# A change to a kernel

A Trainium2 kernel in raw Bass. Each change is traced through the code before it is run; then its result is given, and at the end why.

## The kernel

This version passes the check below. Parts that the changes do not touch are left out, as marked.

~~~python
from contextlib import ExitStack
import concourse.bass as bass
from concourse import mybir
F32 = mybir.dt.float32
I32 = mybir.dt.int32
BF16 = mybir.dt.bfloat16
U32 = mybir.dt.uint32
F32R = mybir.dt.float32r
ALU = mybir.AluOpType
ACT = mybir.ActivationFunctionType
AX = mybir.AxisListType
P = 128
BIG = 1.0e30
EPS = 1e-5
SLOPE = 0.2
def build(nc, x, src, dst, gW, att_src, att_dst, g_bias, gW_res, ln1_g, ln1_b, ln2_g, ln2_b,
          f_w1, f_b1, f_w2, f_b2, Wr, br, ln_g, ln_b, W1, b1, W2, b2, out):
    N, D = x.shape
    HEADS, HD = att_src.shape
    HID = f_w1.shape[1]
    E = Wr.shape[1]
    KC = D // P
    MC = HID // P
    NT = -(-N // P)
    NB = -(-NT // 4)
    EB = 256
    NEB = dst.shape[0] // EB
    WIN = NT + 1
    GS = 8
    NG = -(-(NEB + NT - 1) // GS)
    NSTEP = NG * GS
    NK = -(-NSTEP // P)
    GT = 2 * GS
    HC = HD + 1
    AGG = HEADS * HC
    ROW = AGG + HEADS
    WROW = ROW + HEADS
    last_rows = N - (NT - 1) * P
    SLOT = 2 * P
    NS = (2 * N + E * (SLOT - 1)) // SLOT
    CAP = -(-N // SLOT) * SLOT + SLOT
# ... lines 42 to 44 left out
    NGB = 4
    ctx = ExitStack()
    with ctx:
        pe, dve, act, pool, sp = nc.tensor, nc.vector, nc.scalar, nc.gpsimd, nc.sync
        def sem(name):
            return ctx.enter_context(nc.semaphore(name))
        def dram(name, shape, dt=F32):
            return nc.dram_tensor(name, shape, dt, kind="Internal").ap()
        def cut(tensor, offset, *shape):
            size = 1
            for d in shape:
                size *= d
            names = "abcd"[:len(shape)]
            return tensor[:, offset:offset + size].rearrange(
                f"p ({' '.join(names)}) -> p {' '.join(names)}", **{n: d for n, d in zip(names, shape)})
# ... lines 60 to 70 left out
        WSZ = KC * HID
        PIECE = 512
        NPIECE = 2 * WSZ // PIECE
        split_w = dram("split_w", [E + 1, 2, 2, P, WSZ])
        bank = [ctx.enter_context(nc.psum_tensor(f"bank{i}", [P, 512], F32)) for i in range(8)]
        def keep(name, shape, dt=F32):
            return ctx.enter_context(nc.sbuf_tensor(name, shape, dt))
        ident = keep("ident", [P, P])
# ... lines 79 to 81 left out
        ones = keep("ones", [P, P])
# ... lines 83 to 95 left out
        win = cut(win_mem, 0, WIN, WROW)
        early = ExitStack()
        def sb1(name, shape, dt=F32):
            return early.enter_context(nc.sbuf_tensor(name, shape, dt))
# ... lines 100 to 106 left out
        gath = [part(i * GT * ROW, GT, ROW) for i in range(NGB)]
        onehot = [part(OH0 + i * GT * P, GT, P) for i in range(2)]
        onehot16 = [half_part(OT0 + i * GT * P // 2) for i in range(2)]
# ... lines 110 to 154 left out
        seg_new = [sb1(f"seg_new{i}", [HEADS * GS, EB]) for i in range(2)]
        seg_last = [sb1(f"seg_last{i}", [HEADS * GS, EB]) for i in range(2)]
        seg_max = sb1("seg_max", [HEADS * GS, EB])
        asrc = sb1("asrc", [P, 2, GS, HEADS])
        cand = sb1("cand", [P, 2, GS, 3, HEADS + 1], BF16)
        cand_rest = sb1("cand_rest", [P, 2, GS, HEADS])
        old = sb1("old", [P, GS, 2 * HEADS])
        newm = sb1("newm", [P, GS, HEADS])
        found, running = sb1("found", [P, HEADS, GS + 1]), sb1("running", [P, HEADS, GS + 1])
        topm, reset_wide = sb1("topm", [P, GS, HEADS]), sb1("reset_wide", [P, HEADS, GS + 1])
# ... lines 165 to 176 stand in the diff
        SBUF_END = 229344
        table_at = [SBUF_END]
# ... lines 179 to 187 left out
        slot_i = sb4("slot_i", [1, 3, NS], I32)
# ... lines 189 to 191 left out
        def sb2(name, shape, dt=F32):
            return middle.enter_context(nc.sbuf_tensor(name, shape, dt))
        BUF = GT * ROW
# ... lines 195 to 224 left out
        both = sb2("both", [P, 4, E], BF16)
# ... lines 226 to 231 left out
        middle.close()
        late = ExitStack()
# ... lines 234 to 243 stand in the diff
        b2_b = cut(win_mem, 0, E, D)
        expert_mem = sb3("expert_mem", [P, 6 * XROW + 6 * D + 4 * SLOT + 2 * KC * SLOT])
        xin = [cut(expert_mem, i * 2 * XROW, SLOT // SQ, KC * SQ) for i in range(3)]
        xmeta = [cut(expert_mem, i * 2 * XROW + 2 * D, 2, 1 + E) for i in range(3)]
        o = 6 * XROW
        yout = [cut(expert_mem, o + i * 2 * D, 2, D) for i in range(3)]
# ... lines 250 to 259 left out
        pool_const, dve_const, dve_step, act_step, pool_step = (
            sem(n) for n in ("pool_const", "dve_const", "dve_step", "act_step", "pool_step"))
# ... lines 262 to 277 left out
        gathered = [sem(f"gathered{i}") for i in range(NGB)]
        seg_loaded = [sem(f"seg_loaded{i}") for i in range(2)]
        oh_ready, oht_ready, oh_wide = sem("oh_ready"), sem("oht_ready"), sem("oh_wide")
        oht_step = sem("oht_step")
        places_loaded = [sem(f"places_loaded{i}") for i in range(2)]
        asrc_ready, asrc_turned = sem("asrc_ready"), sem("asrc_turned")
        scanned, masked = sem("scanned"), sem("masked")
        cand_turned, cand_high, cand_left, cand_middle, cand_split = (
            sem(n) for n in ("cand_turned", "cand_high", "cand_left", "cand_middle", "cand_split"))
        maxima_made, maxima_read = sem("maxima_made"), sem("maxima_read")
        scale_taken, parts_ready = sem("scale_taken"), sem("parts_ready")
        edge_vals, scored, weights_ready, weighted = sem("edge_vals"), sem("scored"), sem("weights_ready"), sem("weighted")
        summed, added = sem("summed"), sem("added")
# ... lines 291 to 343 left out
        def step(ins):
            ins.then_inc(dve_step, 1)
            dve_steps[0] += 1
            return dve_steps[0]
# ... lines 348 to 488 left out
        COLS = (7, 8, 10)
# ... lines 490 to 515 left out
        def prep_pe(i):
# ... lines 517 to 528 left out
            if i in COLS:
# ... lines 530 to 533 left out
                at = COLS.index(i)
# ... lines 535 to 542 left out
        def prep_dve(i):
# ... lines 544 to 595 left out
            if i == 6:
# ... lines 597 to 603 left out
                dve.tensor_copy(rows_p, rows_d[:, :, 1:EB + 1]).then_inc(places_made, 1)
# ... lines 605 to 607 left out
                dve.tensor_scalar(rows_n, rows_n, -BIG, None, ALU.mult).then_inc(new_ready, 1)
            if i in COLS:
                target = (src_col, dst_col, last_col)[COLS.index(i)]
                for j in range(2):
                    dve.wait_ge(cols_turned, 2 * COLS.index(i) + j + 1)
                    dve.tensor_copy(target[:, :, j], bank[5 + j][:, 0:NK * P]).then_inc(cols_copied, 1)
# ... lines 614 to 618 left out
        b_asrc, b_cand = bank[0], bank[0]
        EW, MW = 3 * 2 * HEADS, 3 * (HEADS + 1)
        E_CUT = 512 // EW
        edge_banks = ((bank[1], 0, 0, E_CUT), (bank[7], 0, E_CUT, GT))
        MS0 = (GT - E_CUT) * EW
        assert MS0 + GS * MW <= 512
        b_ms = bank[7][:, MS0:MS0 + GS * MW]
# ... lines 626 to 635 stand in the diff
        LATE = [(3 * QUART + k, 3 * QUART + k + 1) for k in range(QUART)]
        PIECES_M = [(0, QUART), (QUART, 2 * QUART), (2 * QUART, 3 * QUART)] + LATE
        NM = len(PIECES_M)
        def piece_of(t):
            return next(m for m, (a, z) in enumerate(PIECES_M) if a <= t < z)
# ... lines 641 to 643 left out
        def pieces_of(g):
            return range(N_PIECES * g // (NG - 2), N_PIECES * (g + 1) // (NG - 2)) if 0 <= g < NG - 2 else range(0)
# ... lines 646 to 648 left out
        def load_piece(i):
            e, which, q = piece_at(i)
            columns = (HID, D)[which]
            whole, part = (1, columns // PIECE) if columns >= PIECE else (PIECE // columns, 1)
            at, width = q // part * whole, min(columns, PIECE)
            if i >= 2:
                sp.wait_ge(piece_low, i - 1)
            sp.dma_start(piece_full[i % 2][:, :].rearrange("p (k c) -> p k c", k=whole),
                         W_pieces[which][e][:, at:at + whole, q % part * width:(q % part + 1) * width]).then_inc(piece_loaded[i % 2], 16)
        def store_piece(i):
            e, which, q = piece_at(i)
# ... lines 660 to 667 left out
        def high_piece(i):
            act.wait_ge(piece_loaded[i % 2], 16 * (i // 2 + 1))
            if i >= 2:
                act.wait_ge(piece_stored[i % 2], 32 * (i // 2))
                act.wait_ge(piece_low, i - 1)
            act.copy(piece_hi[i % 2][:, :], piece_full[i % 2][:, :]).then_inc(piece_high, 1)
        def low_piece(i):
            dve.wait_ge(piece_high, i + 1)
            if i >= 2:
                dve.wait_ge(piece_stored[i % 2], 32 * (i // 2))
            low(dve, piece_lo[i % 2][:, :], piece_full[i % 2][:, :], piece_hi[i % 2][:, :]).then_inc(piece_low, 1)
# ... lines 679 to 748 left out
        def residual_product(w):
            pe.wait_ge(xn_loaded[w % 2], 16 * (w // 2 + 1))
            if w >= 1:
                pe.wait_ge(res_kept, w)
            if w == 0:
                pe.wait_ge(res_consts, 16 * (KC + 1))
            for k in range(KC):
                pe.matmul(b_res, xn_in[w % 2][:, k * P:(k + 1) * P], Wres[:, k, :], start=(k == 0), stop=False)
            pe.matmul(b_res, ones[0:1, :], bias_row[0:1, :], start=False, stop=True).then_inc(res_made, 1)
        def keep_residual(w):
# ... lines 759 to 761 left out
            act.copy(res_out[w % 2][:, :], b_res).then_inc(res_kept, 1)
        def edges_act():
            words = {}
            def window(g, k):
                if g not in words:
                    words[g] = act.value_load(win_word[0:1, g:g + 1], min_val=0, max_val=(1 << 27) - 1)
                w = words[g] & 63
                if k:
                    w = w + ((words[g] >> (3 + 3 * k)) & 7)
                return nc.s_assert_within(w, 0, WIN - 1, skip_runtime_bounds_check_because="a step's window is at most WIN - 1")
            def read_old(g):
                if g >= 1:
                    act.wait_ge(scale_taken, g)
                act.copy(reset_wide[:, :, 1:GS + 1], reset[:, g, :].unsqueeze(1).to_broadcast([P, HEADS, GS]))
                for k in range(GS):
                    ins = act.copy(old[:, k, :], win[:, window(g, k), AGG:WROW])
                ins.then_inc(old_read, 1)
            act.wait_ge(h_kept, NT)
            act.wait_ge(resets_kept, 1)
            act.wait_ge(cols_copied, 2 * 3)
            act.wait_ge(new_ready, 1)
            act.wait_ge(steps_stored, 32)
# ... lines 784 to 789 stand in the diff
                    if n >= 1:
                        act.wait_ge(asrc_turned, n)
                    act.copy(asrc[:, :, :, :], gb[:, :, :, AGG:ROW].rearrange("p k j h -> p j k h")).then_inc(asrc_ready, 1)
                    o16 = onehot16[n % 2]
                    if n >= 2:
                        act.wait_ge(maxima_made, n - 1)
                        act.wait_ge(oh_wide, n - 1)
                    for t in range(GT):
                        k = n * GS + t // 2
                        ins = act.activation(o16[:, t, :], iota16[:, :], ACT.Abs, scale=-1.0, bias=dst_col[:, k, t % 2:t % 2 + 1])
# ... lines 800 to 839 stand in the diff
            pe.wait_ge(h_kept, NT)
            pe.wait_ge(xnT_ready, KC * NB)
            pe.wait_ge(dve_const, 3)
# ... lines 843 to 859 stand in the diff
                    if g >= 1:
                        pe.wait_ge(scored, g)
                    for t in range(GT):
                        ins = pe.matmul(edge_bank(t), onehot_t[g % 2][:, t, :], parts[:, t // 2, :, :].rearrange("p i c -> p (i c)"),
# ... lines 864 to 873 stand in the diff
                    pe.wait_ge(cand_split, n + 1)
                    if n >= 1:
                        pe.wait_ge(maxima_read, n)
                    if g >= 0:
                        pe.wait_ge(scored, g + 1)
# ... lines 879 to 883 left out
        def sum_step(g, k):
            at = g * GS + k
            pe.wait_ge(weighted, NM * g + piece_of(2 * k + 1) + 1)
            pe.wait_ge(oh_wide, g + 1)
            if at >= 3:
                pe.wait_ge(added, at - 2)
            for j in range(2):
                ins = pe.matmul(bank[4 + at % 3][:, 0:AGG], onehot[g % 2][:, 2 * k + j, :], gath[g % NGB][:, 2 * k + j, 0:AGG],
                                start=(j == 0), stop=(j == 1))
            ins.then_inc(summed, 1)
        def edges_dve():
            words = {}
            def window(g, k):
                if g not in words:
                    words[g] = dve.value_load(win_word[0:1, g:g + 1], min_val=0, max_val=(1 << 27) - 1)
                w = words[g] & 63
                if k:
                    w = w + ((words[g] >> (3 + 3 * k)) & 7)
                return nc.s_assert_within(w, 0, WIN - 1, skip_runtime_bounds_check_because="a step's window is at most WIN - 1")
            def node_chain(g):
# ... lines 904 to 929 left out
                if g >= 1:
                    dve.wait_ge(edge_vals, g)
# ... lines 932 to 934 left out
                step(dve.tensor_tensor(newm[:, :, :], topm[:, :, :], nodeval[:, :, 0:HEADS], ALU.add))
                t = step(dve.tensor_tensor(old[:, :, 0:HEADS], old[:, :, 0:HEADS], nodeval[:, :, 0:HEADS], ALU.add))
                yield
                dve.wait_ge(dve_step, t)
                step(dve.scalar_tensor_tensor(nodeval[:, :, HEADS:2 * HEADS], newm[:, :, :], SLOPE, newm[:, :, :], ALU.mult, ALU.max))
                t = step(dve.scalar_tensor_tensor(shift0[:, :, :], old[:, :, 0:HEADS], SLOPE, old[:, :, 0:HEADS], ALU.mult, ALU.max))
# ... lines 941 to 949 stand in the diff
                yield
                dve.wait_ge(dve_step, t)
                t = step(dve.tensor_copy(parts[:, :, 1, :], rest[:, :, :]))
                yield
                dve.wait_ge(dve_step, t)
                dve.tensor_tensor(parts[:, :, 2, :], rest[:, :, :], parts[:, :, 1, :], ALU.subtract).then_inc(parts_ready, 1)
            def messages(g, m):
                first_, end = PIECES_M[m]
# ... lines 958 to 1031 stand in the diff
        res_loaded, rows_loaded, x1_written, dispatched = (
            [sem(f"{n}{i}") for i in range(2)] for n in ("res_loaded", "rows_loaded", "x1_written", "dispatched"))
# ... lines 1034 to 1036 left out
        res_used, merged, out_turned, outT_ready, out_split, base_ready = (
            sem(n) for n in ("res_used", "merged", "out_turned", "outT_ready", "out_split", "base_ready"))
        hid_made, hid_ready, hid_low, ff_made, x1_ready = (
            sem(n) for n in ("hid_made", "hid_ready", "hid_low", "ff_made", "x1_ready"))
        z_ready, z_used, z_turned, zT_ready = sem("z_ready"), sem("z_used"), sem("z_turned"), sem("zT_ready")
        logits_made, logits_read, probs_shifted, probs_ready = (
            sem(n) for n in ("logits_made", "logits_read", "probs_shifted", "probs_ready"))
# ... lines 1044 to 1049 stand in the diff
        def z_bank(b, k):
            return bank[(4 if b < NB - 2 else 0) + k]
# ... lines 1052 to 1075 left out
        def layer_sp():
            pieces_stored(sp, N_PIECES)
            sp.wait_ge(summed, GS * (NG - 3))
            for i, to in enumerate((fw1_hi, fw1_lo)):
                sp.dma_start(to.rearrange("p a b -> p (a b)").bitcast(F32), split_w[E, 0, i, :, :]).then_inc(w1_loaded, 16)
            sp.wait_ge(summed, GS * (NG - 2))
            for i, to in enumerate((fw2_hi, fw2_lo)):
                sp.dma_start(to.rearrange("p a b -> p (a b)").bitcast(F32), split_w[E, 1, i, :, :]).then_inc(w2_loaded, 16)
            sp.wait_ge(summed, GS * (NG - 1))
            sp.dma_start(g2_row, ln2_g.unsqueeze(0).to_broadcast([P, D])).then_inc(layer_vectors, 16)
# ... lines 1086 to 1088 left out
            sp.wait_ge(added, GS * NG)
            sp.dma_start(cst, f_b2.unsqueeze(0).to_broadcast([P, D])).then_inc(layer_vectors, 16)
            sp.dma_start(ln2_b_row, ln2_b.unsqueeze(0).to_broadcast([P, D])).then_inc(layer_vectors, 16)
            sp.wait_ge(filling_ready, 1)
            sp.dma_start(out[NT * P:, :].rearrange("(p i) c -> p i c", i=2), filling[:, :, 0:D]).then_inc(filled_sp, 16)
            sp.dma_start(expert_rows[E * CAP:, :].rearrange("(p i) c -> p i c", i=2), filling[:, :, :]).then_inc(filled_sp, 16)
            for b in range(-2, NB):
                if 2 <= b + 4 < NB:
                    load_residual(b + 4)
                if 2 <= b + 2 < NB:
# ... lines 1099 to 1106 stand in the diff
                sp.wait_ge(res_used, b - 1)
            if b == 0:
                sp.wait_ge(residual_written[0], 16 * ((NT + 1) // 2))
                sp.wait_ge(residual_written[1], 16 * (NT // 2))
            sp.dma_start(res_in[i][:, 0:n, :], residual[batch_rows(b), :].rearrange("(t p) d -> p t d", p=P)).then_inc(res_loaded[i], 16)
        def load_rows(b):
            n, i = batch_tiles(b), b % 2
            if b >= 2:
                sp.wait_ge(base_ready, b - 1)
# ... lines 1116 to 1119 left out
            if n > 1:
                sp.dma_start(x_in[i][:, 0:n - 1, :], x[tiles_before(b) * P:(NT - 1) * P, :].rearrange("(t p) d -> p t d", p=P)).then_inc(rows_loaded[i], 16)
            sp.dma_start(x_in[i][0:last_rows, n - 1, :], x[(NT - 1) * P:N, :]).then_inc(rows_loaded[i], 16)
        def row_loads(b):
            return 16 * (b // 2 + 1) + (16 if b == NB - 1 and batch_tiles(b) > 1 else 0)
        def layer_act():
            act.wait_ge(small_loaded, 16 * n_small)
            act.wait_ge(added, GS * NG)
# ... lines 1128 to 1161 left out
        def norm_z(b, i):
            first_, end = z_parts(b)[i]
# ... lines 1164 to 1167 left out
            for j in range(first_, end):
                ins = act.activation(zrow[:, j, :], rows[b % 4][:, j, :], ACT.Identity,
                                     scale=z_rs[:, 0, j:j + 1], bias=z_nm[:, 0, j:j + 1])
# ... lines 1171 to 1189 left out
        def norm_merged(b):
            _, _, rstd = norm_bufs[0]
# ... lines 1192 to 1196 left out
        def norm_rows(b):
            for j in range(batch_tiles(b)):
                ins = act.activation(win[:, tiles_before(b) + j, 0:D].rearrange("p (a k i) -> p k a i", k=KC, i=SQ),
                                     rows[b % 4][:, j, :].rearrange("p (k a i) -> p k a i", k=KC, i=SQ), ACT.Identity,
                                     scale=z_rs[:, 1, j:j + 1], bias=z_nm[:, 1, j:j + 1])
# ... lines 1202 to 1331 left out
        def layer_dve_program():
# ... lines 1333 to 1471 left out
            for b in range(-2, NB + 1):
# ... lines 1473 to 1515 left out
                            gates_rows(b - 1)
                if b == NB - 1:
# ... lines 1518 to 1525 stand in the diff
        par_ready, tok_taken, slot_turned, slot_scaled, slot_low = (
            sem(n) for n in ("par_ready", "tok_taken", "slot_turned", "slot_scaled", "slot_low"))
        ehid_made, gelu_done, ehid_low_done = (sem(n) for n in ("ehid_made", "gelu_done", "ehid_low_done"))
        y_made, y_read, y_ready = sem("y_made"), sem("y_read"), sem("y_ready")
        def layer_ended(eng):
# ... lines 1531 to 1533 left out
            eng.wait_ge(base_ready, NB)
            eng.wait_ge(hid_low, MC * NB)
            eng.wait_ge(merged, NB)
            eng.wait_ge(ff_made, NT)
# ... lines 1538 to 1546 left out
        def experts_sp():
            sp.wait_ge(slots_ready, 1)
            for e in range(1, E, 2):
                at = sp.value_load(fill_at[0:1, e:e + 1], min_val=0, max_val=E * CAP)
                sp.dma_start(expert_rows[bass.ds(at, SLOT), :].rearrange("(p i) c -> p i c", i=2), filling[:, :, :]).then_inc(filled_sp, 16)
# ... lines 1552 to 1554 left out
                sp.wait_ge(piece_stored[i], 32 * ((N_PIECES + 1 - i) // 2))
            expert, row, changed = {}, {}, {}
# ... lines 1557 to 1577 stand in the diff
            pick(0)
            load_w1(0)
# ... lines 1580 to 1582 left out
            for j in range(NS + 3):
                if 1 <= j < NS:
                    pick(j)
                if j < NS:
                    if j >= 3:
                        sp.wait_ge(slot_turned, j - 2)
                        sp.wait_ge(tok_taken, j - 2)
                    for a in range(P // SQ):
# ... lines 1591 to 1602 stand in the diff
                dve.wait_ge(dve_step, step(ins))
            cnt, slots, upto = [per_exp[:, i, :] for i in range(3)]
            slots_i = per_exp[:, 3, :].bitcast(I32)
            sj, se, ss, su, sr = [slot_f[:, i, :] for i in range(5)]
            dve.tensor_copy(fill_at[:, :], filled[0:1, :]).then_inc(slots_ready, 1)
            v(dve.tensor_scalar(cnt, iota_row[:, 0:E], float(CAP), None, ALU.mult))
# ... lines 1609 to 1621 left out
            v(dve.tensor_scalar(sr, sr, float(SLOT), None, ALU.mult))
            v(dve.scalar_tensor_tensor(sr, se, float(CAP), sr, ALU.mult, ALU.add))
            v(dve.tensor_scalar(ss, su, -1.0, 1.0, ALU.mult, ALU.add))
            v(dve.tensor_tensor(sr, sr, ss, ALU.mult))
            v(dve.scalar_tensor_tensor(sr, su, float(E * CAP), sr, ALU.mult, ALU.add))
# ... lines 1627 to 1632 stand in the diff
            expert = {}
            def take(j):
                e = expert[j] = dve.value_load(slot_i[0:1, 0, j:j + 1], min_val=0, max_val=E - 1)
# ... lines 1636 to 1645 left out
                dve.tensor_copy(slot_gate[:, j % NTB, :].unsqueeze(2), xmeta[j % 3][:, :, bass.ds(e + 1, 1)]).then_inc(tok_taken, 1)
# ... lines 1647 to 1669 left out
            for j in range(NS + 3):
                jt, jf, js = j - 1, j - 2, j - 3
# ... lines 1672 to 1682 left out
        def experts_act():
            act.wait_ge(slots_ready, 1)
            for e in range(0, E, 2):
                at = act.value_load(fill_at[0:1, e:e + 1], min_val=0, max_val=E * CAP)
                act.dma_start(expert_rows[bass.ds(at, SLOT), :].rearrange("(p i) c -> p i c", i=2), filling[:, :, :]).then_inc(filled_act, 16)
            layer_ended(act)
            def scale_rows(j):
# ... lines 1690 to 1696 left out
                for k in range(KC):
                    for d in (xin_full[:, k, :], xin_hi[i][:, k, :]):
                        ins = act.activation(d.rearrange("p (b j) -> p b j", j=SQ), xin_turned[:, :, k, :], ACT.Identity,
                                             scale=par[j % 3][:, k:k + 1], bias=par[j % 3][:, KC + k:KC + k + 1])
                ins.then_inc(slot_scaled, 1)
            for j in range(NS + 2):
                jt, jf = j - 1, j - 2
                for m in range(MC):
                    if 0 <= jf < NS:
                        at = (MC // 2) * jf + m // 2
# ... lines 1707 to 1709 left out
                        if jf >= 2 and m == 0:
                            act.wait_ge(y_made, 2 * (jf - 1))
# ... lines 1712 to 1716 left out
        def experts_pool():
            layer_ended(pool)
            for js in range(NS):
                pool.wait_ge(y_ready, 2 * js + 2)
                if js >= 1:
                    pool.wait_ge(slot_added, 32 * js)
# ... lines 1723 to 1726 left out
        def experts_pe():
            layer_ended(pe)
            for j in range(NS + 3):
                jf, js = j - 2, j - 3
# ... lines 1731 to 1737 stand in the diff
                            pe.wait_ge(gelu_done, at - 3)
                        for k in range(KC):
                            ins = split_product(bank[1 + m % 4][:, 0:SLOT], [w[i][:, k, m * P:(m + 1) * P] for w in (w1_hi, w1_lo)],
                                                [a[i][:, k, :] for a in (xin_hi, xin_lo)], k == 0, k == KC - 1)
                        ins.then_inc(ehid_made, 1)
# ... lines 1743 to 1749 stand in the diff
                        for m in range(MC):
                            ins = split_product(bank[5 + t][:, 0:D], [h[i][:, m, t * P:(t + 1) * P] for h in (ehid_hi, ehid_lo)],
                                                [w[i][:, m, :] for w in (w2_hi, w2_lo)], m == 0, m == MC - 1)
# ... lines 1753 to 1805 left out
~~~

## The check

Each version is built for the chip and then run in the instruction-level simulator with its race detector on. The run must end, and the outputs must be finite and agree with the reference within bounds. A version can fail by a data race, a semaphore race, a deadlock, NaN or inf, wrong values, a read of memory that it has not written, or a refusal by the build. The simulator fills memory that was never written with NaN and refuses most reads of bytes that still belong to an earlier tile. The race detector takes semaphore waits and drains, with what follows from them, as order. Queue order serves between TensorE's matmuls and transposes, except in the row-tile case below; on another engine it does not order a compute instruction's write after an earlier compute instruction's read, whatever the distance. It also counts as data races, when nothing orders them, two engines on one PSUM bank and 32-partition quadrant, reads included; two matmuls from different row tiles of one tiling mode into one bank and quadrant; and two Pool instructions in which different Q7 cores both read or both write the same 16 partitions, the cores being counted from each operand's start partition. A wait on an engine's compute instruction covers its earlier compute instructions. Most reads of SBUF or PSUM bytes last written under another tensor's name are refused, padding included.

## Change 1, to the kernel above

~~~diff
--- before.py
+++ after.py
@@ -165,12 +165,12 @@
         nodeval = sb1("nodeval", [P, GS, 2 * HEADS])
         parts = sb1("parts", [P, GS, 3, 2 * HEADS], BF16)
         edge_sum = sb1("edge_sum", [P, GT, 2 * HEADS])
-        max_sum = sb1("max_sum", [P, GS, HEADS + 1])
         rest = sb1("rest", [P, GS, 2 * HEADS])
-        shift0 = sb1("shift0", [P, GS, HEADS])
+        max_sum = rest[:, :, 0:HEADS + 1]
+        shift0 = topm
         absent = sb1("absent", [P, GS])
-        exponent = sb1("exponent", [P, GT + GS, HEADS])
-        score, scale_arg = exponent[:, 0:GT, :], exponent[:, GT:GT + GS, :]
+        exponent = [sb1(f"exponent{i}", [P, GT + GS, HEADS]) for i in range(2)]
+        wgt, scale = [e[:, 0:GT, :] for e in exponent], [e[:, GT:GT + GS, :] for e in exponent]
         piece_full = [sb1(f"piece_full{i}", [P, PIECE]) for i in range(2)]
         piece_hi, piece_lo = ([sb1(f"piece_{n}{i}", [P, PIECE], F32R) for i in range(2)] for n in ("hi", "lo"))
         early.close()
@@ -234,10 +234,12 @@
         def sb3(name, shape, dt=F32):
             return late.enter_context(nc.sbuf_tensor(name, shape, dt))
         NTB = 6
-        eround = sb3("expert_rounded", [P, 8 * WSZ + 4 * MC * SLOT + 4 * KC * SLOT], F32R)
-        w1_hi, w1_lo = [[cut(eround, (2 * s_ + i) * WSZ, KC, HID) for i in range(2)] for s_ in range(2)]
-        w2_hi, w2_lo = [[cut(eround, (4 + 2 * s_ + i) * WSZ, MC, D) for i in range(2)] for s_ in range(2)]
-        o = 8 * WSZ
+        WEIGHTS = 4 * BUF
+        eround = sb3("expert_rounded", [P, WEIGHTS + 4 * MC * SLOT + 4 * KC * SLOT], F32R)
+        w1_hi, w1_lo = [[cut(eround, at + i * WSZ, KC, HID) for at in (BUF, 0)] for i in range(2)]
+        w2_hi, w2_lo = [[cut(eround, at + i * WSZ, MC, D) for at in (3 * BUF, 2 * BUF)] for i in range(2)]
+        assert 2 * WSZ <= BUF
+        o = WEIGHTS
         ehid_hi, ehid_lo = [[cut(eround, o + (2 * s_ + i) * MC * SLOT, MC, SLOT) for i in range(2)] for s_ in range(2)]
         o += 4 * MC * SLOT
         xin_hi, xin_lo = [[cut(eround, o + (2 * s_ + i) * KC * SLOT, KC, SLOT) for i in range(2)] for s_ in range(2)]
@@ -626,10 +628,9 @@
         def edge_bank(t):
             b, o_, first_, _ = edge_banks[0 if t < E_CUT else 1]
             return b[:, o_ + (t - first_) * EW:o_ + (t - first_ + 1) * EW]
-        b_exp = bank[2][:, 0:(GT + GS) * HEADS].rearrange("p (t h) -> p t h", h=HEADS)
-        wgt, scale = b_exp[:, 0:GT, :], b_exp[:, GT:GT + GS, :]
         b_res = bank[3][:, 0:D]
         assert NT < NG
+        EARLY, MIDST = 2, 5
         n_small = 1 + KC + 3 + 3 * E
         n_table = 16 * NB
         QUART = GT // 4
@@ -784,6 +785,11 @@
             act.wait_ge(place_rows_stored, 16)
             for g in range(-1, NG + 1):
                 n = g + 1
+                if 0 <= g < NG:
+                    act.wait_ge(oh_ready, g + 1)
+                    if g >= 2:
+                        act.wait_ge(summed, GS * (g - 2) + GS)
+                    act.copy(onehot[g % 2], onehot16[g % 2]).then_inc(oh_wide, 1)
                 if n < NG:
                     gb = gath[n % NGB].rearrange("p (k j) c -> p k j c", j=2)
                     act.wait_ge(gathered[n % NGB], 16 * GT * (n // NGB + 1))
@@ -800,40 +806,31 @@
                     ins.then_inc(act_step, 1)
                     act.wait_ge(act_step, n + 1)
                     act.activation(o16, o16, ACT.Relu, scale=-1.0, bias=ones[:, 0:1]).then_inc(oh_ready, 1)
+                    read_old(n)
                     oht = onehot_t[n % 2].rearrange("p t n -> p (t n)")
                     act.wait_ge(places_loaded[n % 2], 16 * (n // 2 + 1))
                     act.activation(oht, oht, ACT.Abs, scale=-1.0, bias=iota_col[:, 0:1]).then_inc(oht_step, 1)
-                    for i in pieces_of(n):
-                        high_piece(i)
-                    act.wait_ge(oht_step, n + 1)
-                    act.activation(oht, oht, ACT.Relu, scale=-1.0, bias=ones[:, 0:1]).then_inc(oht_ready, 1)
                 if 0 <= g - 1 < NT:
                     keep_residual(g - 1)
                 if n < NG:
-                    values = b_cand[:, EB:EB + P].rearrange("p (j k h) -> p j k h", j=2, k=GS)
                     if n >= 1:
                         act.wait_ge(maxima_made, n)
                     act.copy(cand[:, :, :, 0, HEADS:HEADS + 1],
                              last_col[:, n * GS:(n + 1) * GS, :].rearrange("p k j -> p j k").unsqueeze(3))
-                    act.wait_ge(cand_turned, n + 1)
-                    act.copy(cand[:, :, :, 0, 0:HEADS], values).then_inc(cand_high, 1)
                 if 0 <= g < NG:
                     act.wait_ge(scale_taken, g + 1)
                     act.wait_ge(scored, g + 1)
-                    if g >= 1:
-                        act.wait_ge(weighted, NM * g)
-                        act.wait_ge(added, GS * g)
-                    act.activation(b_exp, exponent[:, :, :], ACT.Exp).then_inc(weights_ready, 1)
+                    act.activation(exponent[g % 2][:, :, :], exponent[g % 2][:, :, :], ACT.Exp).then_inc(weights_ready, 1)
                 if n < NG:
+                    values = b_cand[:, EB:EB + P].rearrange("p (j k h) -> p j k h", j=2, k=GS)
+                    act.wait_ge(cand_turned, n + 1)
+                    act.copy(cand[:, :, :, 0, 0:HEADS], values).then_inc(cand_high, 1)
+                    for i in pieces_of(n):
+                        high_piece(i)
                     act.wait_ge(cand_left, n + 1)
                     act.copy(cand[:, :, :, 1, 0:HEADS], cand_rest[:, :, :, :]).then_inc(cand_middle, 1)
-                if 0 <= g < NG:
-                    act.wait_ge(oh_ready, g + 1)
-                    if g >= 2:
-                        act.wait_ge(summed, GS * (g - 2) + GS)
-                    act.copy(onehot[g % 2], onehot16[g % 2]).then_inc(oh_wide, 1)
-                if n < NG:
-                    read_old(n)
+                    act.wait_ge(oht_step, n + 1)
+                    act.activation(oht, oht, ACT.Relu, scale=-1.0, bias=ones[:, 0:1]).then_inc(oht_ready, 1)
         def edges_pe():
             pe.wait_ge(edge_setup, 1)
             pe.wait_ge(cols_copied, 2 * 3)
@@ -843,17 +840,10 @@
             for g in range(-1, NG + 1):
                 n = g + 1
                 if g >= 1:
-                    for k in range(GS):
+                    for k in range(EARLY, MIDST):
                         sum_step(g - 1, k)
-                        if k == 1 and g - 1 < NT:
-                            residual_product(g - 1)
-                if n < NG:
-                    pe.wait_ge(asrc_ready, n + 1)
-                    if n >= 1:
-                        pe.wait_ge(cand_left, n)
-                    for j in range(2):
-                        ins = pe.transpose(b_asrc[0:HEADS * GS, j * P:(j + 1) * P], asrc[:, j, :, :].rearrange("p k h -> p (k h)"), ident[:, :])
-                    ins.then_inc(asrc_turned, 1)
+                    if g - 1 < NT:
+                        residual_product(g - 1)
                 if 0 <= g < NG:
                     pe.wait_ge(parts_ready, g + 1)
                     pe.wait_ge(oht_ready, g + 1)
@@ -864,10 +854,23 @@
                                         start=True, stop=True)
                     ins.then_inc(edge_vals, 1)
                 if n < NG:
+                    pe.wait_ge(asrc_ready, n + 1)
+                    if n >= 1:
+                        pe.wait_ge(cand_left, n)
+                    for j in range(2):
+                        ins = pe.transpose(b_asrc[0:HEADS * GS, j * P:(j + 1) * P], asrc[:, j, :, :].rearrange("p k h -> p (k h)"), ident[:, :])
+                    ins.then_inc(asrc_turned, 1)
+                if g >= 1:
+                    for k in range(MIDST, GS):
+                        sum_step(g - 1, k)
+                if n < NG:
                     pe.wait_ge(masked, n + 1)
                     for j in range(2):
                         ins = pe.transpose(b_cand[:, EB + j * 64:EB + (j + 1) * 64], seg_max[:, j * P:(j + 1) * P], ident[0:64, 0:64])
                     ins.then_inc(cand_turned, 1)
+                if 0 <= g < NG:
+                    for k in range(EARLY):
+                        sum_step(g, k)
                 if n < NG:
                     o16 = onehot16[n % 2]
                     pe.wait_ge(oh_ready, n + 1)
@@ -941,9 +944,9 @@
                 yield
                 dve.wait_ge(dve_step, t)
                 t = step(dve.tensor_copy(parts[:, :, 0, :], nodeval[:, :, :]))
-                if g >= 1:
-                    dve.wait_ge(weights_ready, g)
-                dve.tensor_tensor(scale_arg, shift0[:, :, :], nodeval[:, :, HEADS:2 * HEADS], ALU.subtract).then_inc(scale_taken, 1)
+                if g >= 2:
+                    dve.wait_ge(weights_ready, g - 1)
+                dve.tensor_tensor(scale[g % 2], shift0[:, :, :], nodeval[:, :, HEADS:2 * HEADS], ALU.subtract).then_inc(scale_taken, 1)
                 yield
                 dve.wait_ge(dve_step, t)
                 t = step(dve.tensor_tensor(rest[:, :, :], nodeval[:, :, :], parts[:, :, 0, :], ALU.subtract))
@@ -958,74 +961,85 @@
                 r = slice(first_, end)
                 rows_ = gath[g % NGB][:, r, 0:AGG].rearrange("p t (h c) -> p t h c", c=HC)
                 dve.wait_ge(weights_ready, g + 1)
-                dve.tensor_tensor(rows_, rows_, wgt[:, r, :].unsqueeze(3).to_broadcast([P, end - first_, HEADS, HC]), ALU.mult).then_inc(weighted, 1)
+                dve.tensor_tensor(rows_, rows_, wgt[g % 2][:, r, :].unsqueeze(3).to_broadcast([P, end - first_, HEADS, HC]), ALU.mult).then_inc(weighted, 1)
             dve.memset(cand[:, :, :, 1:3, HEADS:HEADS + 1], 0.0).then_inc(edge_setup, 1)
             step(dve.memset(reset_wide[:, :, 0:1], -BIG))
             step(dve.memset(found[:, :, 0:1], -BIG))
             dve.wait_ge(table_written, n_table)
             dve.wait_ge(steps_stored, 32)
             dve.wait_ge(dve_step, dve_steps[0])
+            def add_sums(p, k, small):
+                at = p * GS + k
+                acc = win[:, window(p, k), 0:AGG]
+                acc_h = acc.rearrange("p (h c) -> p h c", c=HC)
+                dve.wait_ge(weights_ready, p + 1)
+                if at:
+                    dve.wait_ge(added, at)
+                t_scaled = step(dve.tensor_tensor(acc_h, acc_h, scale[p % 2][:, k, :].unsqueeze(2).to_broadcast([P, HEADS, HC]), ALU.mult))
+                next(small, None)
+                dve.wait_ge(dve_step, t_scaled)
+                dve.wait_ge(summed, at + 1)
+                dve.tensor_tensor(acc, acc, bank[4 + at % 3][:, 0:AGG], ALU.add).then_inc(added, 1)
+                next(small, None)
+            def scores(g):
+                gb = gath[g % NGB]
+                ev = edge_sum[:, :, :]
+                dve.wait_ge(edge_vals, g + 1)
+                for b, o_, first_, end in edge_banks:
+                    t = step(dve.tensor_reduce(ev[:, first_:end, :], b[:, o_:o_ + (end - first_) * EW].rearrange(
+                        "p (t i c) -> p t c i", i=3, c=2 * HEADS), AX.X, ALU.add))
+                dve.wait_ge(dve_step, t)
+                dve.wait_ge(gathered[g % NGB], 16 * GT * (g // NGB + 1))
+                score = wgt[g % 2]
+                t = step(dve.tensor_tensor(score[:, :, :], gb[:, :, AGG:ROW], ev[:, :, 0:HEADS], ALU.add))
+                dve.wait_ge(dve_step, t)
+                t = step(dve.scalar_tensor_tensor(score[:, :, :], score[:, :, :], SLOPE, score[:, :, :], ALU.mult, ALU.max))
+                dve.wait_ge(dve_step, t)
+                dve.tensor_tensor(score[:, :, :], score[:, :, :], ev[:, :, HEADS:16], ALU.subtract).then_inc(scored, 1)
+            def segment_maxima(n):
+                dve.wait_ge(asrc_turned, n + 1)
+                dve.wait_ge(seg_loaded[n % 2], 32 * (n // 2 + 1))
+                if n >= 1:
+                    dve.wait_ge(cand_turned, n)
+                dve.tensor_tensor_scan(seg_max[:, :], seg_new[n % 2][:, :], b_asrc[0:HEADS * GS, 0:EB], -BIG, ALU.add, ALU.max).then_inc(scanned, 1)
+                dve.wait_ge(scanned, n + 1)
+                dve.tensor_tensor(seg_max[:, :], seg_max[:, :], seg_last[n % 2][:, :], ALU.mult).then_inc(masked, 1)
             for g in range(-1, NG + 1):
                 n = g + 1
-                if g >= 0:
-                    small = node_chain(g) if g < NG else iter(())
-                    next(small, None)
-                    for k in range(GS if g >= 1 else 0):
-                        p, at = g - 1, (g - 1) * GS + k
+                small = node_chain(g) if 0 <= g < NG else iter(())
+                next(small, None)
+                if g >= 1:
+                    for k in range(MIDST):
                         if k < QUART:
-                            messages(p, 3 + k)
+                            messages(g - 1, 3 + k)
                             next(small, None)
-                        w = window(p, k)
-                        acc = win[:, w, 0:AGG]
-                        acc_h = acc.rearrange("p (h c) -> p h c", c=HC)
-                        dve.wait_ge(weights_ready, p + 1)
-                        if at:
-                            dve.wait_ge(added, at)
-                        t_scaled = step(dve.tensor_tensor(acc_h, acc_h, scale[:, k, :].unsqueeze(2).to_broadcast([P, HEADS, HC]), ALU.mult))
-                        next(small, None)
-                        dve.wait_ge(dve_step, t_scaled)
-                        dve.wait_ge(summed, at + 1)
-                        dve.tensor_tensor(acc, acc, bank[4 + at % 3][:, 0:AGG], ALU.add).then_inc(added, 1)
-                        next(small, None)
-                    for _ in small:
-                        pass
+                        add_sums(g - 1, k, small)
+                for _ in small:
+                    pass
+                if 0 <= g < NG:
+                    scores(g)
+                if g >= 1:
+                    add_sums(g - 1, 5, iter(()))
                 if n < NG:
-                    for i in pieces_of(n):
-                        low_piece(i)
-                    dve.wait_ge(asrc_turned, n + 1)
-                    dve.wait_ge(seg_loaded[n % 2], 32 * (n // 2 + 1))
-                    if n >= 1:
-                        dve.wait_ge(cand_turned, n)
-                    dve.tensor_tensor_scan(seg_max[:, :], seg_new[n % 2][:, :], b_asrc[0:HEADS * GS, 0:EB], -BIG, ALU.add, ALU.max).then_inc(scanned, 1)
-                    dve.wait_ge(scanned, n + 1)
-                    dve.tensor_tensor(seg_max[:, :], seg_max[:, :], seg_last[n % 2][:, :], ALU.mult).then_inc(masked, 1)
+                    segment_maxima(n)
                 if 0 <= g < NG:
-                    gb = gath[g % NGB]
-                    ev = edge_sum[:, :, :]
-                    dve.wait_ge(edge_vals, g + 1)
-                    for b, o_, first_, end in edge_banks:
-                        t = step(dve.tensor_reduce(ev[:, first_:end, :], b[:, o_:o_ + (end - first_) * EW].rearrange(
-                            "p (t i c) -> p t c i", i=3, c=2 * HEADS), AX.X, ALU.add))
-                    dve.wait_ge(dve_step, t)
-                    dve.wait_ge(gathered[g % NGB], 16 * GT * (g // NGB + 1))
-                    if g >= 1:
-                        dve.wait_ge(weights_ready, g)
-                    t = step(dve.tensor_tensor(score[:, :, :], gb[:, :, AGG:ROW], ev[:, :, 0:HEADS], ALU.add))
-                    dve.wait_ge(dve_step, t)
-                    t = step(dve.scalar_tensor_tensor(score[:, :, :], score[:, :, :], SLOPE, score[:, :, :], ALU.mult, ALU.max))
-                    dve.wait_ge(dve_step, t)
-                    dve.tensor_tensor(score[:, :, :], score[:, :, :], ev[:, :, HEADS:16], ALU.subtract).then_inc(scored, 1)
+                    messages(g, 0)
+                if g >= 1:
+                    add_sums(g - 1, 6, iter(()))
                 if n < NG:
                     values = b_cand[:, EB:EB + P].rearrange("p (j k h) -> p j k h", j=2, k=GS)
                     dve.wait_ge(cand_high, n + 1)
                     dve.tensor_tensor(cand_rest[:, :, :, :], values, cand[:, :, :, 0, 0:HEADS], ALU.subtract).then_inc(cand_left, 1)
                 if 0 <= g < NG:
-                    messages(g, 0)
+                    messages(g, 1)
+                if g >= 1:
+                    add_sums(g - 1, 7, iter(()))
                 if n < NG:
                     dve.wait_ge(cand_middle, n + 1)
                     dve.tensor_tensor(cand[:, :, :, 2, 0:HEADS], cand_rest[:, :, :, :], cand[:, :, :, 1, 0:HEADS], ALU.subtract).then_inc(cand_split, 1)
+                    for i in pieces_of(n):
+                        low_piece(i)
                 if 0 <= g < NG:
-                    messages(g, 1)
                     messages(g, 2)
         w1_loaded, w2_loaded, layer_vectors = sem("w1_loaded"), sem("w2_loaded"), sem("layer_vectors")
         layer_pool, layer_dve = sem("layer_pool"), sem("layer_dve")
@@ -1044,6 +1058,8 @@
         both_ready, gated, counted, places_read, places_ready = (
             sem(n) for n in ("both_ready", "gated", "counted", "places_read", "places_ready"))
         filled_sp, filled_act, filling_ready = sem("filled_sp"), sem("filled_act"), sem("filling_ready")
+        ew1 = [sem(f"expert_w1_{i}") for i in range(2)]
+        ew2 = [sem(f"expert_w2_{i}") for i in range(2)]
         HID_BANK = (2, 3, 7)
         def z_at(b):
             return (2, 5, 6) if b < NB - 1 else (3, 7, 7)
@@ -1099,8 +1115,16 @@
                     load_rows(b + 2)
                 if b >= 0:
                     n = batch_tiles(b)
+                    if b == NB - 1:
+                        sp.wait_ge(base_ready, NB)
+                        load_first(0, ew1)
                     sp.wait_ge(x1_ready, tiles_before(b) + n)
                     sp.dma_start(out[batch_rows(b), :].rearrange("(t p) d -> p t d", p=P), rows[b % 4][:, 0:n, :]).then_inc(x1_written[b % 2], 16)
+            sp.wait_ge(hid_made, MC * NB)
+            load_first(1, ew2)
+        def load_first(which, sems):
+            for part_, to in enumerate((w1_hi, w1_lo) if which == 0 else (w2_hi, w2_lo)):
+                sp.dma_start(to[0].rearrange("p a b -> p (a b)").bitcast(F32), split_w[0, which, part_, :, :]).then_inc(sems[0], 16)
         def load_residual(b):
             n, i = batch_tiles(b), b % 2
             if b >= 2:
@@ -1518,8 +1542,6 @@
                     z_scale(b, 0)
                 if is_batch(b - 1):
                     places(b - 1)
-        ew1 = [sem(f"expert_w1_{i}") for i in range(2)]
-        ew2 = [sem(f"expert_w2_{i}") for i in range(2)]
         slot_in = [sem(f"slot_in{i}") for i in range(3)]
         slot_added, b2_loaded = sem("slot_added"), sem("b2_loaded")
         slots_ready = sem("slots_ready")
@@ -1557,21 +1579,25 @@
             def pick(j):
                 expert[j] = sp.value_load(slot_i[0:1, 0, j:j + 1], min_val=0, max_val=E - 1)
                 row[j] = sp.value_load(slot_i[0:1, 1, j:j + 1], min_val=0, max_val=E * CAP)
-                if j >= 2:
+                if j != 1:
                     changed[j] = sp.value_load(slot_i[0:1, 2, j:j + 1], min_val=0, max_val=1)
             def load_w(j, which, sems):
                 for part, to in enumerate((w1_hi, w1_lo) if which == 0 else (w2_hi, w2_lo)):
                     flat = to[j % 2].rearrange("p a b -> p (a b)").bitcast(F32)
                     from_ = split_w[bass.ds(expert[j], 1), which, part, :, :].rearrange("o p c -> (o p) c")
-                    if j >= 2:
+                    if j != 1:
                         sp.dma_start(flat, from_, cond=changed[j]).then_inc(sems[j % 2], 16)
                     else:
                         sp.dma_start(flat, from_).then_inc(sems[j % 2], 16)
             def load_w1(j):
+                if j == 0:
+                    sp.wait_ge(ew1[0], 32)
                 if j >= 2:
                     sp.wait_ge(ehid_made, MC * (j - 1))
                 load_w(j, 0, ew1)
             def load_w2(j):
+                if j == 0:
+                    sp.wait_ge(ew2[0], 32)
                 if j >= 2:
                     sp.wait_ge(y_made, 2 * (j - 1))
                 load_w(j, 1, ew2)
@@ -1591,12 +1617,12 @@
                         columns = slice(a * KC * SQ, (a + 1) * KC * SQ)
                         sp.dma_start(xin[j % 3][a * SQ:(a + 1) * SQ, :, :], expert_rows[bass.ds(row[j], SLOT), columns].rearrange("(b j) x -> j b x", j=SQ)).then_inc(slot_in[j % 3], 16)
                     sp.dma_start(xmeta[j % 3], expert_rows[bass.ds(row[j], SLOT), D:XROW].rearrange("(t p) c -> p t c", p=P)).then_inc(slot_in[j % 3], 16)
-                if j == 0:
-                    sp.dma_start(b2_b, b2.rearrange("e d -> (e d)").unsqueeze(0).to_broadcast([P, E * D]).rearrange("p (e d) -> p e d", d=D)).then_inc(b2_loaded, 16)
                 if 1 <= j <= NS:
                     load_w2(j - 1)
                 if 1 <= j < NS:
                     load_w1(j)
+                if j == 1:
+                    sp.dma_start(b2_b, b2.rearrange("e d -> (e d)").unsqueeze(0).to_broadcast([P, E * D]).rearrange("p (e d) -> p e d", d=D)).then_inc(b2_loaded, 16)
             sp.wait_ge(slot_added, 16 * 2 * NS)
         def experts_dve():
             def v(ins):
@@ -1627,6 +1653,7 @@
             v(dve.tensor_copy(slot_i[:, 1, :], sr))
             v(dve.tensor_scalar(se, se, float(E - 1), None, ALU.min))
             v(dve.tensor_copy(slot_i[:, 0, :], se))
+            dve.tensor_scalar(slot_i[:, 2, 0:1], se[:, 0:1], 0.0, None, ALU.not_equal)
             dve.tensor_tensor(slot_i[:, 2, 2:NS], se[:, 2:NS], se[:, 0:NS - 2], ALU.not_equal).then_inc(slots_ready, 1)
             dve.wait_ge(slots_ready, 2)
             layer_ended(dve)
@@ -1731,7 +1758,7 @@
                 if 0 <= jf < NS:
                     i = jf % 2
                     pe.wait_ge(slot_low, jf + 1)
-                    pe.wait_ge(ew1[i], 32 * (jf // 2 + 1))
+                    pe.wait_ge(ew1[i], 32 * (jf // 2 + (2 if i == 0 else 1)))
                     for m in range(MC):
                         at = MC * jf + m
                         if at >= 4:
@@ -1743,7 +1770,7 @@
                 if js >= 0:
                     i = js % 2
                     pe.wait_ge(ehid_low_done, (MC // 2) * (js + 1))
-                    pe.wait_ge(ew2[i], 32 * (js // 2 + 1))
+                    pe.wait_ge(ew2[i], 32 * (js // 2 + (2 if i == 0 else 1)))
                     for t in range(2):
                         if js >= 1:
                             pe.wait_ge(y_read, 2 * (js - 1) + t + 1)
~~~

### Trace

1. Hunks in order.
- early tensors: `max_sum` becomes a slice of `rest`, `shift0` becomes `topm`, and `exponent` becomes two SBUF slots that also hold `wgt` and `scale`.
- late layout: `eround` has a weight part of 4*BUF; w1 slots lie at BUF and 0, w2 slots at 3*BUF and 2*BUF.
- `b_exp` (bank 2) goes; EARLY = 2 and MIDST = 5 appear.
- `edges_act`: `oh_wide` and `read_old` move up, `high_piece` and the last `oht` activation move down, Exp runs in place.
- `edges_pe`: sums are split 0-1, 2-4 and 5-7.
- `edges_dve`: helpers `add_sums`, `scores`, `segment_maxima`, in a new order; `low_piece` moves down.
- layer SP: `load_first` preloads expert 0; `ew1` and `ew2` are created earlier.
- experts SP, DVE, PE: `changed[0]`, counts for slot 0, and the `b2_b` load moves to j = 1.

2. `max_sum = rest[:, :, 0:HEADS + 1]`. The literal `ev[:, :, HEADS:16]` against a 2*HEADS width gives HEADS = 8, so the slice has 9 of 16 columns. Can the next chain overwrite `rest` while parts 2 is still computed from it? That read increments `parts_ready`. PE waits `parts_ready` g+1 before its edge matmuls, and `scores(g)` waits `edge_vals` g+1 before chain g+1 begins. Closed. In the other direction, `rest` is written after two `dve_step` waits that cover every earlier DVE instruction.

3. `shift0 = topm`. `newm` reads `topm`; the step after it returns t, and `dve.wait_ge(dve_step, t)` precedes the write of `shift0`. The scale subtraction reads `shift0`, and the same `parts_ready` to `edge_vals` chain orders it before chain g+1. The writer of `topm`, and any other reader, stand in left-out lines.

4. Exponent slots. `scores(2)` writes `wgt[0]`, last read by `messages(0, 0..6)`. Sum step (0,7) waits `weighted` NM*0 + 7, and `add_sums(0,7)` waits `summed` 8 in iteration 1. So those reads finish before iteration 2. `scale[0]` was read by `add_sums(0,k)`, each followed by `dve_step` t_scaled. Exp(0) wrote the slot, and `weights_ready` 1 was waited. Exp(2) waits both `scale_taken` 3 and `scored` 3. All 24 columns of the slot are written before Exp. Closed by those two waits.

5. Space. Two exponents cost 1536 bytes against 768; the removed tensors gave 288 + 256. Net growth is 224 bytes in `early`, whose total cannot be formed. `eround` changes by 4*BUF - 8*WSZ, which the assert `2 * WSZ <= BUF` keeps at zero or above. Its total also depends on left-out lines.

6. PE and DVE sums. At g = 1, PE runs sums (0,2..4), edge matmuls of 1, `asrc` of 2, sums (0,5..7), `cand` of 2, sums (1,0..1). Sum (1,0) is at = 8 and waits `added` 6, met by `add_sums(0,5)`. It waits `weighted` 8, met by `messages(1,0)`, which DVE issues after that add. Sum (1,1) waits `added` 7, met by `add_sums(0,6)`, whose sum is already issued. In iteration 2, sum (1,2) waits `added` 8, met by add (0,7), and piece 1; sum (1,4) uses tile 9, piece 2. DVE then runs adds (1,0) to (1,4) without needing the edge matmuls. Banks 4-6: `added` at-2 means the sum of at-3 has been consumed. At g = NG the residual is skipped, since NT < NG.

7. ACT against the others. `read_old(n)` at iteration g now waits `scale_taken` g+1 before Exp(g). Chain g needs `old_read` g+1 and maxima of g, both from iteration g-1, and sums of g-1, which need `weights_ready` g and `oh_wide` g, also from g-1. The residual of g-1 needs `res_kept` g-1, from ACT iteration g-1. No cycle. The reads of `old` and `shift0` precede `scale_taken`. The printed wait in `read_old` is the same as before, though later waits on `scored` no longer stand in front of it.

8. `oh_wide(g)` waits `summed` 8*(g-1), which PE issues in iteration g-1. `onehot16[n % 2]` is rewritten only after `oh_wide` n-1. PSUM bank 0: the `asrc` transposes wait `cand_left` n, which follows `cand_high` n, so ACT and DVE have left it. The scan ends before the `cand` transposes through `masked`. Bank 7: the edge matmuls wait `parts_ready`, and the maxima wait `scored` g+1.

9. Weight pieces. ACT issues `high_piece(i)` for a whole group before `cand_middle`; DVE issues `low_piece` after waiting `cand_middle` n+1. `high_piece(i)` waits `piece_low` i-1, which means low of i-2. For one or two pieces in a group, i-2 lies in an earlier group and the waits close. With three, the third high piece would wait for the first low piece, which waits behind `cand_middle`: a cycle. Does a group have three? The count is about N_PIECES/(NG-2). The definition of N_PIECES and the input shapes are left out, so neither number can be fixed. This remains an open risk, a deadlock if present.

10. Experts. `ew1[0]` gets 32 from `load_first`; `load_w1(0)` waits 32 and adds 32. PE waits 32*(0+2) = 64 for jf = 0 and 96 for jf = 2; slot 1 keeps 32 and 64. `load_w(2)` waits `ehid_made` MC, so PE has passed 64. The w2 side is the same with `y_made`. The passing code already counts on a conditional copy incrementing when skipped. `slot_i[:, 2, 0:1]` is written after a waited `se`, and the following instruction's `slots_ready` covers it. Element 1 is never read, since `j != 1`.

11. `load_first` reads `split_w[0]` after `pieces_stored(sp, N_PIECES)`. It writes w1 at BUF after `base_ready` NB, and w2 at 3*BUF after `hid_made` MC*NB. Those waits fit regions holding `x_in` and the first FFN weights, but the middle layout is left out. Every later reader uses the late tensor's name.

12. `b2_b` is issued later, at j = 1. Nothing SP waits for up to there needs it, because `load_w2(0)` and `load_w1(1)` have no wait on a finished slot.

13. Weighing. No printed line gives a certain fault. The riskiest new access is the reuse of `exponent[g % 2]`, closed by `summed` in `add_sums(g-2, 7)` and `weights_ready`. Second are the piece cycle of step 9, possible only with three pieces in a group, and the early preload into the middle layout. The forecast is a pass, with deadlock as the main alternative.

Verdict before the run: it passes the check (chance of passing: 62 in 100).

### Result

The version passed the check. It also gave the right result on a Trainium2 chip.

## Why change 1 passed

A near version failed with a data race:

~~~text
PsumBankConflict: PSUM bank conflict (core 0): Activation WRITE(bank2) and the earlier DVE READ(bank2) both use PSUM bank 2, partitions 0-31, and nothing orders them: the earlier instruction is DVE instruction #312 and engine Activation is only synchronized with DVE instructions through #311.
Prior Instruction I-24275 : DVE TensorTensor out=[dt.float32@win_mem_set:R[DVE_tmp_24286][[14000, 128], [1, 264]]] in=[dt.float32@win_mem_set:R[DVE_tmp_24286][[14000, 128], [1, 264]], dt.float32@bank2_set+168:[[512, 128], [1, 8], [0, 33]]] op=AluOpType.mult  update:S[dve_step]++1
[cut]
~~~

From that version to this one (the hunks that bear on the fault; 2 others are left out):

~~~diff
--- before.py
+++ after.py
@@ -166,10 +166,10 @@
         parts = sb1("parts", [P, GS, 3, 2 * HEADS], BF16)
         edge_sum = sb1("edge_sum", [P, GT, 2 * HEADS])
-        max_sum = sb1("max_sum", [P, GS, HEADS + 1])
         rest = sb1("rest", [P, GS, 2 * HEADS])
-        shift0 = sb1("shift0", [P, GS, HEADS])
+        max_sum = rest[:, :, 0:HEADS + 1]
+        shift0 = topm
         absent = sb1("absent", [P, GS])
-        exponent = sb1("exponent", [P, GT + GS, HEADS])
-        score, scale_arg = exponent[:, 0:GT, :], exponent[:, GT:GT + GS, :]
+        exponent = [sb1(f"exponent{i}", [P, GT + GS, HEADS]) for i in range(2)]
+        wgt, scale = [e[:, 0:GT, :] for e in exponent], [e[:, GT:GT + GS, :] for e in exponent]
         piece_full = [sb1(f"piece_full{i}", [P, PIECE]) for i in range(2)]
         piece_hi, piece_lo = ([sb1(f"piece_{n}{i}", [P, PIECE], F32R) for i in range(2)] for n in ("hi", "lo"))
@@ -629,7 +629,4 @@
             b, o_, first_, _ = edge_banks[0 if t < E_CUT else 1]
             return b[:, o_ + (t - first_) * EW:o_ + (t - first_ + 1) * EW]
-        NEXP = (GT + GS) * HEADS
-        b_exp = [bank[2][:, i * NEXP:(i + 1) * NEXP].rearrange("p (t h) -> p t h", h=HEADS) for i in range(2)]
-        wgt, scale = [b[:, 0:GT, :] for b in b_exp], [b[:, GT:GT + GS, :] for b in b_exp]
         b_res = bank[3][:, 0:D]
         assert NT < NG
@@ -824,8 +821,5 @@
                     act.wait_ge(scale_taken, g + 1)
                     act.wait_ge(scored, g + 1)
-                    if g >= 2:
-                        act.wait_ge(weighted, NM * (g - 1))
-                        act.wait_ge(added, GS * (g - 1))
-                    act.activation(b_exp[g % 2], exponent[:, :, :], ACT.Exp).then_inc(weights_ready, 1)
+                    act.activation(exponent[g % 2][:, :, :], exponent[g % 2][:, :, :], ACT.Exp).then_inc(weights_ready, 1)
                 if n < NG:
                     values = b_cand[:, EB:EB + P].rearrange("p (j k h) -> p j k h", j=2, k=GS)
~~~

The riskiest spot is Exp(g) overlapping the adds of g-1. `scores(g)` now precedes `add_sums(g - 1, 5, ...)`, and Exp waits only `scale_taken` and `scored`. In the near version `b_exp` had two slots in bank 2. The message's `bank2_set+168` is slot 0, k = 5: 16*8 + 5*8 = 168. So DVE #312 is an `add_sums(p, 5)` with even p, likely p = 0. #311 is likely the `scored` subtract. Exp(1) then writes slot 1 beside that read: different bytes, same bank. At g = 1 the near version's `added` wait is skipped. The base kernel was protected by `act.wait_ge(added, GS * g)`.

The rule, from the message, the stated check and the Trainium skill's PSUM page, is that two engines may not use one bank and quadrant unordered, even at different bytes. The page reports error 1004 and damaged data; the near version on a chip is not run.

Here `act.activation(exponent[g % 2][:, :, :], exponent[g % 2][:, :, :], ACT.Exp)` stays in SBUF, where between these ACT and DVE instructions only bytes matter. Slot reuse is closed: sum (g-2, 7) waits `weighted`, DVE waits its `summed`, each scale read is waited through `dve_step`, and Exp(g) waits `scored`.

The trace in hindsight. The forecast was right. Step 4 decided it, by closing the reuse of the two slots; its counts hold (NM = 7, `summed` 8). It never says why the slots are outside PSUM: bank 2 shared by Exp and the adds goes untested, though step 1 lists the removal of `b_exp`. No step that bears on the verdict is false. Step 2 closes too broadly: the `dve_step` wait before the write of `rest` reaches only the copy into `parts[:, :, 0, :]`, so it need not cover the scale subtraction issued after that copy. That is harmless here, since the subtraction does not touch `rest`. Steps 3, 5, 7, 9 and 11 leaned on left-out lines. The pass settles that these inputs meet no deadlock from step 9's piece cycle, that space suffices, and that the early preload raises no reported race in the simulator. Step 10 leaned on the passing code for the increment of a skipped conditional copy; the run agrees with it.

To carry over. When a PSUM result is double-buffered and its writer's wait is relaxed by one group, check the bank as well as the bytes: two slots in one bank and quadrant still conflict between ACT and DVE, whereas SBUF slots need only their own reuse ordered.
